# A change to a kernel

A Trainium2 kernel in raw Bass. Each change is traced through the code before it is run; then its result is given, and at the end why.

## The inputs

The reference program's inputs, by name, type and shape:

~~~text
L0_attn_a_resid: float32 [4, 1024, 256]
L0_attn_a_norm_w: float32 [256]
L0_attn_a_skip_w: float32 [512, 256]
L0_attn_a_in_w: float32 [512, 256]
L0_attn_a_conv_w: float32 [512, 4]
L0_attn_a_conv_b: float32 [512]
L0_attn_a_wd1: float32 [128, 512]
L0_attn_a_wd2: float32 [512, 128]
L0_attn_a_wd2_b: float32 [512]
L0_attn_a_wB: float32 [16, 512]
L0_attn_a_wC: float32 [16, 512]
L0_attn_a_A_log: float32 [512, 16]
L0_attn_a_W_D: float32 [512]
L0_attn_a_out_w: float32 [256, 512]
L0_attn_b_Wq: float32 [256, 256]
L0_attn_b_Wk: float32 [256, 256]
L0_attn_b_Wv: float32 [256, 256]
L0_attn_b_Wu: float32 [256, 256]
L0_attn_b_Wo: float32 [256, 256]
L0_ffn_W_q: float32 [256, 128]
L0_ffn_keys: float32 [2, 64, 64]
L0_ffn_down_embed: float32 [512, 256]
L0_ffn_up_embed: float32 [512, 256]
L0_ffn_gate_w: float32 [256, 1024]
L0_ffn_up_w: float32 [256, 1024]
L0_ffn_down_w: float32 [1024, 256]
~~~

## The kernel

This version passes the check below. Parts that the changes do not touch are left out, as marked.

~~~python
from contextlib import ExitStack
import numpy as np
import concourse.bass as bass
from concourse import mybir
FP32 = mybir.dt.float32
FP32R = mybir.dt.float32r
BF16 = mybir.dt.bfloat16
ALU = mybir.AluOpType
ACT = mybir.ActivationFunctionType
AX = mybir.AxisListType
P = 128
BATCH, SEQ, D = 4, 1024, 256
TOKENS = BATCH * SEQ
CHUNK = 512
CHUNKS = TOKENS // CHUNK
TILES = CHUNK // P
KD = D // P
E, N, R, TAPS = 512, 16, 128, 4
KE = E // P
EPS = 1e-5
EXP_LN_SET = "natural_log_exp_and_others"
# ... lines 22 to 25 left out
class Chain:
    def __init__(self, eng, sem):
        self.eng, self.sem, self.base, self.k = eng, sem, 0, 0
    def link(self, ins):
        self.k += 1
        ins.then_inc(self.sem, 1)
        self.eng.wait_ge(self.sem, self.base + self.k)
    def enter(self, i, steps):
        self.outer, self.steps = self.base + self.k, steps
        self.base, self.k = self.outer + i * steps, 0
    def leave(self, times):
        assert self.k == self.steps, f"{self.k} links in the loop's body"
        self.base, self.k = self.outer + times * self.steps, 0
def in_time(ap):
    return ap.rearrange("x (b p h) -> x b h p", b=2, h=2)
# ... lines 41 to 44 left out
def mamba(nc, res, dram, shared, norms):
# ... lines 46 to 48 left out
    with ctx:
        def sb(name, shape, dt=FP32):
            return ctx.enter_context(nc.sbuf_tensor("m_" + name, shape, dt))
        def sem(name):
            return ctx.enter_context(nc.semaphore("m_" + name))
        def ps(name, shape):
            return ctx.enter_context(nc.psum_tensor("m_" + name, shape, FP32))
        early = shared.high[:, 1, :].rearrange("p (m d e) -> p m d e", m=2, d=KD)
# ... lines 57 to 69 left out
        ident = shared.ident
# ... lines 71 to 73 left out
        mhalf = sb("mhalf", [P, 2, TILES])
        nothing = sb("nothing", [P, KE, TAPS - 1])
        pause = sb("pause", [P, 2])
        stats = sb("stats", [P, TILES, 6])
        mv = sb("mv", [P, 2, TILES, 2])
# ... lines 79 to 89 left out
        gate = [blocks(shared.even[:, 1, :]), sb("gate", [P, TILES, E])[:, :, :]]
# ... lines 91 to 120 left out
        dve_own, act_own, pool_own = sem("dve_own"), sem("act_own"), sem("pool_own")
# ... lines 122 to 192 left out
        FETCH, PARTS = SECOND_LAST + C_RING, PIECES * KE
# ... lines 194 to 830 left out
        self.turned = sb("turned", [P, KE * TAPS * P + KE * (TAPS - 1 + CHUNK)])
# ... lines 832 to 834 left out
        self.zs = nc.alloc_sbuf_tensor_at("zs", [P, 2, KD, CHUNK], FP32R, offset=at_z)
        self.late = sb("late", [P, KD * P + 2 * 2 * KEYS])
        self.ident = sb("ident", [P, P])
        self.wq = self.late[:, 0:KD * P].rearrange("p (k w) -> p k w", k=KD)
        self.keyz = self.late[:, KD * P:].rearrange("p (t h k) -> p t h k", t=2, h=2)
        self.QT = self.turned[:, 0:CHUNKS * CHUNK].rearrange("p (c t) -> p c t", c=CHUNKS)
class Between:
    def __init__(self, nc, sb):
        at = nc.sbuf_base
        self.SW = sb("SW", [P, 2, TILES * TOP * KEYS])
        self.z = nc.alloc_sbuf_tensor_at("z_att", [P, 2, KD, SEQ], FP32R, offset=at)
        self.zn = sb("zns", [P, 2, TILES, D])
class Norms:
    def __init__(self, sb):
        self.mv = sb("mv", [P, CHUNKS * TILES, 2])
        self.var = sb("var", [P, CHUNKS * TILES])
        self.inv = sb("inv", [P, CHUNKS * TILES, 1])
def token_statistics(nc, own, norms, res, stats, mv4, pause, c):
    for j in range(TILES):
        last = nc.vector.bn_stats(stats[:, j, :], res[:, TILES * c + j, :])
    own.link(last)
    nc.vector.memset(pause[:, 0:1], 0.0)
    for j in range(TILES):
# ... lines 858 to 866 stand in the diff
            return ctx.enter_context(nc.sbuf_tensor(f"{name}_{what}", shape, dt))
        def sem(what):
            return ctx.enter_context(nc.semaphore(f"{name}_{what}"))
        def ps(what, shape):
            return ctx.enter_context(nc.psum_tensor(f"{name}_{what}", shape, FP32))
# ... lines 872 to 878 stand in the diff
        qs = sb("qs", [P, 2, CHUNK // 2])
# ... lines 880 to 885 left out
        S, W = (between.SW[:, i, :].rearrange("p (j a b) -> p j a b", j=TILES, a=TOP) for i in range(2))
        zq = W[:, 0:2, :, :].rearrange("p j a b -> p (j a b)").rearrange("p (j d) -> p j d", j=TILES)
        zT = W[:, 2:4, :, :].rearrange("p j a b -> p (j a b)").rearrange("p (k t) -> p k t", k=KD)
        csum = sb("csum", [P, TILES])
        sil = sb("sil", [P, 2, CHUNK])
        prod = between.zn[:, 1, :, :].rearrange("p j d -> p (j d)").rearrange("p (i t) -> p i t", i=2)
        H = [sb("H_hi", [P, KM, CHUNK], FP32R), sb("H_lo", [P, KM, CHUNK], FP32R)]
        psG, psU, psX, psO = (ps(s, [P, 2, CHUNK]) for s in ("psG", "psU", "psX", "psO"))
        zn_ready, turn_full, zhi_ready, z_ready = sem("zn_ready"), sem("turn_full"), sem("zhi_ready"), sem("z_ready")
        zq_ready, turnq_full, zT_ready = sem("zq_ready"), sem("turnq_full"), sem("zT_ready")
        q_full, QT_ready = sem("q_full"), sem("QT_ready")
        var_ready, inv_ready = sem("var_ready"), sem("inv_ready")
# ... lines 898 to 902 left out
        out_full, out_free = sem("out_full"), sem("out_free")
        dve_own, pool_own = sem("dve_own"), sem("pool_own")
        w_low = sem("w_low") if first else None
        SPREAD = [P, TILES, TOP, KEYS]
# ... lines 907 to 913 stand in the diff
        block = ctx.enter_context(nc.Block())
        if first:
# ... lines 916 to 931 left out
        def _(pool):
            own = Chain(pool, pool_own)
            def inverse(k, count):
                at = slice(TILES * k, TILES * (k + 1))
                pool.wait_ge(var_ready, count)
                pool.tensor_tensor(norms.inv[:, at, 0], norms.var[:, at], mhalf[:, 0:TILES], ALU.pow).then_inc(inv_ready, 1)
            def chunk(c, n=None, meanwhile=None):
                pool.wait_ge(Rt_ready, c + 1)
                for b in range(2):
                    pool.tensor_tensor(S[:, 2 * b:2 * b + 2, :, :],
# ... lines 942 to 948 stand in the diff
                pool.tensor_tensor(W[:, :, :, :], ex[:, :, 0:TOP].unsqueeze(3).to_broadcast(SPREAD),
                                   ex[:, :, TOP:TOP + KEYS].unsqueeze(2).to_broadcast(SPREAD),
                                   ALU.mult).then_inc(SW_ready, 1)
            def low(i):
                for part in range(KE):
                    at = slice(CHUNK * part, CHUNK * (part + 1))
# ... lines 955 to 958 left out
            if first:
# ... lines 960 to 968 left out
                with pool.Fori(3, 5) as c:
                    chunk(c, c - 1)
                with pool.Fori(5, CHUNKS) as c:
# ... lines 972 to 982 stand in the diff
        @block.tensor
        def _(pe):
# ... lines 985 to 993 left out
            def turned(out, x):
                for k in range(KD):
                    for j in range(TILES):
                        last = nc.tensor.transpose(out[:, k, j * P:(j + 1) * P], x[:, j, k * P:(k + 1) * P], ident[:, :])
                return last
            def asked(out, x):
                for k in range(KD):
                    last = nc.tensor.matmul(out, wq[:, k, :], x[:, k, :], start=k == 0, stop=k == KD - 1)
                return last
# ... lines 1003 to 1009 stand in the diff
                    return [((slice(None), m, k, slice(None)), (slice(None), k, slice(None))) for k in range(KD)]
                pe.wait_ge(g_free, KM * c + i + 1)
                split_mm(psG[:, i % 2, :], upper, z, column(2 * i if i < KH else KH + i)).then_inc(g_full, 1)
# ... lines 1013 to 1023 left out
            def chunk(c, more, n=None):
                pe.wait_ge(z_ready, c + 1)
                start = first and isinstance(c, int) and c == 0
                for i in range(KM):
# ... lines 1028 to 1030 left out
                    if i == 0:
                        pe.wait_ge(qs_ready, c + 1)
                        for b in range(2):
                            for t in range(2):
                                last = nc.tensor.matmul(psX[:, 0, (2 * b + t) * P:(2 * b + t + 1) * P],
                                                        qs[:, t, b * P:(b + 1) * P],
                                                        keyz[:, t, :, :].rearrange("p h k -> p (h k)"),
# ... lines 1038 to 1048 stand in the diff
                for i in range(2):
                    pe.wait_ge(out_free, 2 * c + i + 1)
                    for h in range(2):
# ... lines 1052 to 1058 left out
                        if first and not more and j < 2:
                            pe.wait_ge(next_zn, j + 1)
                            turned((psX, psG)[j], (zn, next_zn_half)[j]).then_inc(next_turned, 1)
# ... lines 1062 to 1064 left out
            if first:
                chunk(0, True)
                with pe.Fori(1, 5) as c:
                    chunk(c, True, c - 1)
# ... lines 1069 to 1083 stand in the diff
            chunk(CHUNKS - 1, False)
        @block.scalar
        def _(act):
            pairs = QT[:, :, :].rearrange("x (t s) (u w) -> x t (s u) w", t=2, u=2)
            def prepare(c, asked):
                if asked is not None:
                    act.wait_ge(QT_ready, asked)
                nc.scalar.activation(qs[:, :, :], pairs[:, :, c, :], ACT.Copy).then_inc(qs_ready, 1)
# ... lines 1092 to 1094 left out
            def keep(k, ps):
                nc.scalar.activation(in_time(QT[:, k, :]), ps.rearrange("x (b h p) -> x b h p", b=2, h=2),
                                     ACT.Copy).then_inc(QT_ready, 1)
# ... lines 1098 to 1100 left out
            def chunk(c, more, n=None, k=None):
                for i in range(KM):
                    act.wait_ge(g_full, KM * c + i + 1)
                    act.wait_ge(u_free, KM * c + i + 1)
                    nc.scalar.activation(sil[:, i % 2, :], psG[:, i % 2, :], ACT.Silu).then_inc(g_free, 1)
                    if i > 0:
                        high(c, i - 1)
                    if i == 0:
                        act.wait_ge(route_full, c + 1)
# ... lines 1110 to 1122 stand in the diff
                        whole = shared.turned[:, 2 * KD * 2 * D:2 * KD * 4 * D].rearrange("p (k w) -> p k w", k=KD)
                        nc.scalar.activation(shared.ws[:, 0, :, :], whole, ACT.Copy).then_inc(ws_high, 1)
                high(c, KM - 1)
                if first and not more:
                    for half, ps in enumerate((psX, psG)):
                        act.wait_ge(next_turned, half + 1)
# ... lines 1129 to 1135 stand in the diff
                chunk(0, True)
                with act.Fori(0, 2) as b:
                    chunk(2 * b + 1, True, 2 * b, b + 2)
                    chunk(2 * b + 2, True, 2 * b + 1, b + 6)
# ... lines 1140 to 1154 stand in the diff
                chunk(6, True)
            chunk(CHUNKS - 1, False)
        @block.vector
        def _(dve):
            own = Chain(dve, dve_own)
            nc.vector.memset(pause[:, 1:2], 0.0).then_inc(g_free, 2)
            nc.vector.memset(pause[:, 2:3], 0.0).then_inc(u_free, 2)
            nc.vector.memset(pause[:, 3:4], 0.0).then_inc(out_free, 2)
            nc.vector.memset(pause[:, 4:5], 0.0).then_inc(lo_ready, 2)
            def normalise(to, c):
                for j in range(TILES):
                    i = TILES * c + j
                    last = nc.vector.tensor_scalar(to[:, j, :], res[:, i, :], norms.mv[:, i, 0:1],
                                                   norms.inv[:, i, 0:1], ALU.subtract, ALU.mult)
                return last
            def statistics(k):
                own.link(token_statistics(nc, own, norms, res, stats, mv4, pause, k))
# ... lines 1172 to 1184 stand in the diff
                dve.wait_ge(Rt_ready, c + 1)
                nc.vector.memset(pause[:, 0:1], 0.0)
# ... lines 1187 to 1211 left out
            def coefficients(c):
# ... lines 1213 to 1221 left out
                nc.vector.tensor_scalar(edge, edge, 1.0, None, ALU.add).then_inc(C_ready, 1)
            def product(c, i):
# ... lines 1224 to 1226 left out
                nc.vector.tensor_tensor(prod[:, i % 2, :], psU[:, i % 2, :], sil[:, i % 2, :],
                                        ALU.mult).then_inc(u_free, 1)
            def low(c, i):
# ... lines 1230 to 1236 stand in the diff
                        low(c, i - 1)
                    if i == 0:
# ... lines 1239 to 1244 stand in the diff
                        nc.vector.tensor_scalar(norms.var[:, 0:SEQ_TILES], norms.mv[:, 0:SEQ_TILES, 1], EPS, None,
                                                ALU.add).then_inc(next_var, 1)
                    if i == KH + 1 and more:
                        normalise(zn, c + 1).then_inc(zn_ready, 1)
# ... lines 1249 to 1251 left out
                if first and not more:
# ... lines 1253 to 1261 left out
                    for half, ps in enumerate((psX, psG)):
                        dve.wait_ge(next_high, half + 1)
                        at = slice(half * CHUNK, (half + 1) * CHUNK)
                        nc.vector.tensor_tensor(between.z[:, 1, :, at], ps[:, :, :],
                                                between.z[:, 0, :, at].bitcast(FP32), ALU.subtract)
                for i in range(2):
                    dve.wait_ge(out_full, 2 * c + i + 1)
                    x = res[:, :, :].rearrange("p (s h) d -> p s (h d)", h=2)[:, 2 * c + i, :]
# ... lines 1270 to 1281 stand in the diff
                    question(2, 0, 1)
                def start_third():
# ... lines 1284 to 1292 left out
                chunk(4, True)
                with dve.Fori(5, CHUNKS - 1) as c:
                    own.enter(c - 5, 9)
# ... lines 1296 to 1315 stand in the diff
HEADS, HD = 16, 16
SEQ_TILES = SEQ // P
Q_SCALE = 0.25
def attention(nc, res, dram, norms, shared, between):
    ctx = ExitStack()
    with ctx:
        def sb(what, shape, dt=FP32):
            return ctx.enter_context(nc.sbuf_tensor("a_" + what, shape, dt))
        def sem(what):
            return ctx.enter_context(nc.semaphore("a_" + what))
# ... lines 1326 to 1328 left out
        KV_COLUMNS, Q_COLUMNS, U_COLUMNS = 0, 2 * D, 3 * D
        wo = sb("wo", [P, KD, D])
        ident = shared.ident
        same_head = sb("same_head", [P, P])
        mhalf = sb("mhalf", [P, TILES, HEADS])
        pause = sb("pause", [P, 6])
        stats = sb("stats", [P, TILES, 6])
        mv4 = sb("mv4", [P, TILES, 2])
        zn = between.zn[:, :, :, :].rearrange("p h j d -> p (h j) d")
        z = [between.z[:, part, :, :] for part in range(2)]
        kv = sb("kv", [P, SEQ_TILES, 2 * D])
        qT = shared.z[:, :, :, :].rearrange("p a k t -> p (a k t)").rearrange("p (k t) -> p k t", k=KD)
        kvh = sb("kvh", [P, KD, P])
        square = sb("square", [P, SEQ_TILES, D])
# ... lines 1343 to 1348 stand in the diff
        acc = ps("acc", [P, 2, CHUNK])
        ou = ps("ou", [P, TILES, 2 * D])
        w_o, const_ready = sem("w_o"), sem("const_ready")
        turn_full, z_high, z_low = sem("turn_full"), sem("z_high"), sem("z_low")
        var_ready, inv_ready, zn_ready = sem("var_ready"), sem("inv_ready"), sem("zn_ready")
        ring_full, ring_free = sem("ring_full"), sem("ring_free")
        acc_full, kvh_ready, ou_full, ou_free = sem("acc_full"), sem("kvh_ready"), sem("ou_full"), sem("ou_free")
# ... lines 1356 to 1362 stand in the diff
        assert FIRST_Q == KV + SEQ_TILES
        def start(b):
            return FIRST + JOBS * b
# ... lines 1366 to 1370 left out
        def _(pool):
# ... lines 1372 to 1377 left out
            pool.affine_select(out=blocks, in_=blocks, compare_op=ALU.is_ge, fill=0.0, base=HD - 1,
                               pattern=[[HD, P // HD], [0, HD]], channel_multiplier=-1).then_inc(const_ready, 1)
            def inverse_norms(b):
                for h in range(HALVES):
# ... lines 1382 to 1394 stand in the diff
                terms = [(a[i], b[j]) for a, b in terms for i, j in ((0, 0), (0, 1), (1, 0))]
                for n, (a, b) in enumerate(terms):
                    last = nc.tensor.matmul(out, a, b, start=n == 0, stop=n == len(terms) - 1)
# ... lines 1398 to 1433 stand in the diff
                    for g in range(KD):
                        i = KD * half + g
                        pe.wait_ge(ring_free, first + i - 1)
                        at = Q_COLUMNS + g * P
                        split_mm(ring[:, i % 2, :], [([m[:, k, at:at + P] for m in w],
                                                      [x[:, k, half * CHUNK:(half + 1) * CHUNK] for x in z])
                                                     for k in range(KD)]).then_inc(ring_full, 1)
            def heads_out(b, half):
                for t in range(TILES * half, TILES * (half + 1)):
                    j = t % TILES
                    pe.wait_ge(ou_free, SEQ_TILES * b + t + 1)
                    split_mm(ou[:, j, D:], [([x[:, k, t * P:(t + 1) * P] for x in z],
                                             [m[:, k, U_COLUMNS:U_COLUMNS + D] for m in w]) for k in range(KD)])
                    if t == 0:
                        pe.wait_ge(ring_free, start(b))
                        pe.wait_ge(kvh_ready, b + 1)
                    for g in range(KD):
# ... lines 1451 to 1466 stand in the diff
                    for h in range(2):
                        for g in range(KD):
                            last = nc.tensor.matmul(acc[:, i, h * D:(h + 1) * D],
# ... lines 1470 to 1475 stand in the diff
            with pe.Fori(0, BATCH - 1) as b:
# ... lines 1477 to 1497 stand in the diff
                    act.wait_ge(ring_full, first + j + 1)
                    nc.scalar.activation(kv[:, j, 0:D], ring[:, j % 2, 0:D], ACT.Relu, scale=Q_SCALE)
                    nc.scalar.activation(kv[:, j, D:], ring[:, j % 2, D:], ACT.Copy).then_inc(ring_free, 1)
            def queries(first):
                for half in range(HALVES):
                    for g in range(KD):
                        i = KD * half + g
                        act.wait_ge(ring_full, first + i + 1)
                        nc.scalar.activation(qT[:, g, half * CHUNK:(half + 1) * CHUNK], ring[:, i % 2, :], ACT.Relu,
                                             scale=Q_SCALE).then_inc(ring_free, 1)
            def heads_out(b, half):
                for t in range(TILES * half, TILES * (half + 1)):
                    act.wait_ge(ou_full, SEQ_TILES * b + t + 1)
                    nc.scalar.activation(square[:, t, :], ou[:, t % TILES, 0:D], ACT.Square).then_inc(square_ready, 1)
                    nc.scalar.activation(su[:, t, :], ou[:, t % TILES, D:], ACT.Silu).then_inc(su_ready, 1)
            def back(first):
                for i in range(2):
                    act.wait_ge(ring_full, first + i + 1)
                    nc.scalar.activation(ogT[:, 2 * i:2 * i + 2, :].rearrange("p h d -> p (h d)"), ring[:, i, :],
                                         ACT.Copy).then_inc(ring_free, 1)
            keys_values(KV)
            queries(FIRST_Q)
            with act.Fori(0, BATCH - 1) as b:
# ... lines 1521 to 1523 left out
                keys_values(start(b) + KV)
                back(start(b) + BACK[0])
                queries(start(b) + Q)
# ... lines 1527 to 1534 stand in the diff
            nc.vector.memset(pause[:, 2:3], 0.0).then_inc(out_free, 2)
            nc.vector.memset(pause[:, 3:4], 0.0).then_inc(ou_free, TILES)
            def normalise(n):
                dve.wait_ge(inv_ready, n)
                for half in range(HALVES):
                    for j in range(TILES * half, TILES * (half + 1)):
                        i = SEQ_TILES * n + j
                        last = nc.vector.tensor_scalar(zn[:, j, :], res[:, i, :], norms.mv[:, i, 0:1],
                                                       norms.inv[:, i, 0:1], ALU.subtract, ALU.mult)
                    last.then_inc(zn_ready, 1)
            def low_z(n, half):
# ... lines 1546 to 1616 stand in the diff
            return ctx.enter_context(nc.sbuf_tensor(name, shape, dt))
        res = sb("res", [P, TOKENS // P, D])
        shared, norms = Shared(nc, sb), Norms(sb)
# ... lines 1620 to 1666 left out
~~~

## The check

Each version is built for the chip and then run in the instruction-level simulator with its race detector on. The run must end, and the outputs must be finite and agree with the reference within bounds. A version can fail by a data race, a semaphore race, a deadlock, NaN or inf, wrong values, a read of memory that it has not written, or a refusal by the build. The simulator fills memory that was never written with NaN and refuses most reads of bytes that still belong to an earlier tile.

## Change 1, to the kernel above

~~~diff
--- before.py
+++ after.py
@@ -858,9 +858,9 @@
         last = nc.vector.bn_aggr(mv4[:, j, :], stats[:, j, :])
     own.link(last)
     return nc.vector.tensor_copy(norms.mv[:, :, :].rearrange("p (c j) v -> p c j v", j=TILES)[:, c, :, :], mv4[:, :, :])
+ASKED_FIRST, LATE_TILES = (CHUNKS // 2, 0), slice(TILES * 5, TILES * CHUNKS)
 def ffn(nc, res, dram, name, shared, between, norms, first, out=None):
     ASKED = {1: 2, 2: 6, 3: 3, 4: 7} if first else {0: 1, 1: 5, 2: 2, 3: 6, 4: 3, 5: 7}
-    Q0, Z0 = (0, 0) if first else (2, 1)
     ctx = ExitStack()
     with ctx:
         def sb(what, shape, dt=FP32):
@@ -872,7 +872,7 @@
         keyz, ident, wq, QT = shared.keyz, shared.ident, shared.wq, shared.QT
         z = [shared.zs[:, part, :, :] for part in range(2)]
         pause = sb("pause", [P, 5])
-        mhalf = sb("mhalf", [P, SEQ_TILES])
+        mhalf = sb("mhalf", [P, 3 * TILES])
         stats = sb("stats", [P, TILES, 6])
         mv4 = sb("mv4", [P, TILES, 2])
         zn = between.zn[:, 0, :, :]
@@ -907,7 +907,7 @@
         next_zn_half = between.zn[:, 1, :, :]
         def tile(t):
             return Rt[:, :, t, :, :]
-        stored = sem("stored")
+        stored = sem("stored") if out is not None else None
         if first:
             ws_whole, ws_high, next_var, next_inv = sem("ws_whole"), sem("ws_high"), sem("next_var"), sem("next_inv")
             next_zn, next_turned, next_high = sem("next_zn"), sem("next_turned"), sem("next_high")
@@ -942,7 +942,7 @@
                                        Rt[:, b, 0, :, 0:TOP].unsqueeze(3).to_broadcast([P, 2, TOP, KEYS]),
                                        Rt[:, b, 1, :, :].unsqueeze(2).to_broadcast([P, 2, TOP, KEYS]), ALU.add)
                 if n is not None:
-                    pool.wait_ge(q_full, Q0 + n + 1)
+                    pool.wait_ge(q_full, n + 1)
                 if meanwhile is not None:
                     meanwhile(2)
                 pool.wait_ge(ex_ready, c + 1)
@@ -972,11 +972,14 @@
                     chunk(c)
                 pool.wait_ge(next_var, 1)
                 at = slice(0, SEQ_TILES)
-                pool.tensor_tensor(norms.inv[:, at, 0], norms.var[:, at], mhalf[:, :], ALU.pow).then_inc(next_inv, 1)
+                pool.tensor_tensor(norms.inv[:, at, 0], norms.var[:, at], mhalf[:, 0:SEQ_TILES],
+                                   ALU.pow).then_inc(next_inv, 1)
             else:
-                for k in (0, 4, 1, 5, 2, 6, 3, 7):
-                    inverse(k, 1)
-                with pool.Fori(0, 6) as c:
+                chunk(0, 0)
+                pool.wait_ge(var_ready, 1)
+                pool.tensor_tensor(norms.inv[:, LATE_TILES, 0], norms.var[:, LATE_TILES], mhalf[:, :],
+                                   ALU.pow).then_inc(inv_ready, 1)
+                with pool.Fori(1, 6) as c:
                     chunk(c, c)
                 with pool.Fori(6, CHUNKS) as c:
                     chunk(c)
@@ -1003,7 +1006,7 @@
             def turn(c, n):
                 pe.wait_ge(zn_ready, c)
                 if n is not None:
-                    pe.wait_ge(QT_ready, Q0 + n + 1)
+                    pe.wait_ge(QT_ready, n + 1)
                 turned(psX, zn).then_inc(turn_full, 1)
             def hidden(c, i):
                 def column(m):
@@ -1038,11 +1041,11 @@
                                                         start=True, stop=True)
                         last.then_inc(route_full, 1)
                     if i == 1 and n is not None:
-                        pe.wait_ge(zq_ready, Q0 + n + 1)
+                        pe.wait_ge(zq_ready, n + 1)
                         pe.wait_ge(Rt_ready, c + 1)
                         turned(psX, zq).then_inc(turnq_full, 1)
                     if i == 3 and n is not None:
-                        pe.wait_ge(zT_ready, Q0 + n + 1)
+                        pe.wait_ge(zT_ready, n + 1)
                         asked(psX[:, 0, :], zT).then_inc(q_full, 1)
                 if start:
                     pe.wait_ge(w_low, 3)
@@ -1069,15 +1072,6 @@
                 with pe.Fori(5, CHUNKS - 1) as c:
                     chunk(c, True)
             else:
-                pe.wait_ge(zq_ready, 1)
-                turned(psX, zn).then_inc(turnq_full, 1)
-                pe.wait_ge(zq_ready, 2)
-                turned(psU, zq).then_inc(turnq_full, 1)
-                pe.wait_ge(zT_ready, 1)
-                asked(psG[:, 0, :], zT).then_inc(q_full, 1)
-                pe.wait_ge(zT_ready, 2)
-                asked(psG[:, 1, :], prod).then_inc(q_full, 1)
-                pe.wait_ge(QT_ready, 2)
                 with pe.Fori(0, 6) as c:
                     chunk(c, True, c)
                 chunk(6, True)
@@ -1110,13 +1104,13 @@
                         nc.scalar.activation(Rt[:, :, :, :, :].rearrange("p b t h k -> p (b t h k)"), psX[:, 0, :],
                                              ACT.Copy).then_inc(Rt_ready, 1)
                     if i == 2 and k is not None:
-                        act.wait_ge(turnq_full, Q0 + n + 1)
+                        act.wait_ge(turnq_full, n + 1)
                         nc.scalar.activation(zT, psX[:, :, :], ACT.Copy).then_inc(zT_ready, 1)
                     if i == 3:
                         act.wait_ge(dif_ready, c + 1)
                         nc.scalar.activation(ex[:, :, :], ex[:, :, :], ACT.Exp).then_inc(exp_ready, 1)
                     if i == 4 and k is not None:
-                        act.wait_ge(q_full, Q0 + n + 1)
+                        act.wait_ge(q_full, n + 1)
                         keep(k, psX[:, 0, :])
                     if i == 6 and first and not more:
                         act.wait_ge(ws_whole, 16)
@@ -1129,7 +1123,7 @@
                         nc.scalar.activation(between.z[:, 0, :, half * CHUNK:(half + 1) * CHUNK], ps[:, :, :],
                                              ACT.Copy).then_inc(next_high, 1)
                 if more:
-                    prepare(c + 1, None if k is None else Q0 + n + 1)
+                    prepare(c + 1, None if k is None else n + 1)
                     high_z(c + 1)
             if first:
                 prepare(0, None)
@@ -1140,15 +1134,7 @@
                 with act.Fori(5, CHUNKS - 1) as c:
                     chunk(c, True)
             else:
-                act.wait_ge(turnq_full, 1)
-                nc.scalar.activation(zT, psX[:, :, :], ACT.Copy).then_inc(zT_ready, 1)
-                nc.scalar.activation(z[0][:, :, :], psX[:, :, :], ACT.Copy).then_inc(zhi_ready, 1)
-                act.wait_ge(turnq_full, 2)
-                nc.scalar.activation(prod[:, :, :], psU[:, :, :], ACT.Copy).then_inc(zT_ready, 1)
-                for i in range(2):
-                    act.wait_ge(q_full, i + 1)
-                    keep(4 * i, psG[:, i, :])
-                prepare(0, Q0)
+                prepare(0, None)
                 with act.Fori(0, 3) as b:
                     chunk(2 * b, True, 2 * b, b + 1)
                     chunk(2 * b + 1, True, 2 * b + 1, b + 5)
@@ -1172,13 +1158,14 @@
                 per_chunk = norms.var[:, :].rearrange("p (c j) -> p c j", j=TILES)
                 nc.vector.tensor_scalar(per_chunk[:, k, :], mv4[:, :, 1], EPS, None, ALU.add).then_inc(var_ready, 1)
             def question(k, n, inverses):
-                dve.wait_ge(inv_ready, inverses)
-                if not (isinstance(n, int) and n + Q0 == 0):
-                    dve.wait_ge(turnq_full, Q0 + n)
+                if inverses is not None:
+                    dve.wait_ge(inv_ready, inverses)
+                if not (isinstance(n, int) and n == 0):
+                    dve.wait_ge(turnq_full, n)
                 normalise(zq, k).then_inc(zq_ready, 1)
-                dve.wait_ge(zq_ready, Q0 + n + 1)
+                dve.wait_ge(zq_ready, n + 1)
             def low_z(c):
-                dve.wait_ge(zhi_ready, c + Z0)
+                dve.wait_ge(zhi_ready, c)
                 nc.vector.tensor_tensor(z[1][:, :, :], psX[:, :, :], z[0][:, :, :].bitcast(FP32),
                                         ALU.subtract).then_inc(z_ready, 1)
             def highest(c):
@@ -1230,7 +1217,7 @@
                 dve.wait_ge(hi_ready, KM * c + i + 1)
                 nc.vector.tensor_tensor(H[1][:, i, :], prod[:, i % 2, :], H[0][:, i, :].bitcast(FP32),
                                         ALU.subtract).then_inc(lo_ready, 1)
-            def chunk(c, more, prepare=None):
+            def chunk(c, more, prepare=None, early=None):
                 for i in range(KM):
                     product(c, i)
                     if i > 0:
@@ -1239,6 +1226,8 @@
                         highest(c)
                     if i == 3:
                         normalise_softmax(c)
+                        if early is not None:
+                            early()
                     if i == KH - 2:
                         coefficients(c)
                     if i == KH and first and not more:
@@ -1270,12 +1259,12 @@
                     nc.vector.tensor_tensor(x, x, psO[:, i, :], ALU.add).then_inc(out_free, 1)
                     if i == 0 and more:
                         low_z(c + 1)
-                if first:
+                if first and more:
                     dve.wait_ge(out_free, 2 * c + 4)
                     nc.vector.memset(pause[:, 0:1], 0.0)
                     token_statistics(nc, own, norms, res, stats, mv4, pause, c)
+            nc.vector.memset(pause[:, 0:1], 0.0).then_inc(z_ready, 1)
             if first:
-                nc.vector.memset(pause[:, 0:1], 0.0).then_inc(z_ready, 1)
                 def start_second():
                     statistics(2)
                     statistics(3)
@@ -1296,20 +1285,16 @@
                     chunk(c, True)
                     own.leave(CHUNKS - 6)
             else:
-                nc.vector.tensor_scalar(norms.var[:, :], norms.mv[:, :, 1], EPS, None, ALU.add).then_inc(var_ready, 1)
-                dve.wait_ge(inv_ready, 1)
-                normalise(zn, 0).then_inc(zq_ready, 1)
-                dve.wait_ge(inv_ready, 2)
-                normalise(zq, 4).then_inc(zq_ready, 1)
-                low_z(0)
-                question(1, 0, 3)
-                dve.wait_ge(q_full, 2)
-                with dve.Fori(0, 2) as b:
-                    own.enter(b, 2 * 7)
-                    chunk(2 * b, True, lambda: question(b + 5, 2 * b + 1, CHUNKS))
-                    chunk(2 * b + 1, True, lambda: question(b + 2, 2 * b + 2, CHUNKS))
-                    own.leave(2)
-                chunk(4, True, lambda: question(7, 5, CHUNKS))
+                def late_statistics():
+                    own.link(token_statistics(nc, own, norms, res, stats, mv4, pause, CHUNKS - 1))
+                    nc.vector.tensor_scalar(norms.var[:, LATE_TILES], norms.mv[:, LATE_TILES, 1], EPS, None,
+                                            ALU.add).then_inc(var_ready, 1)
+                question(1, 0, None)
+                chunk(0, True, lambda: question(5, 1, 1), late_statistics)
+                chunk(1, True, lambda: question(2, 2, None))
+                chunk(2, True, lambda: question(6, 3, None))
+                chunk(3, True, lambda: question(3, 4, None))
+                chunk(4, True, lambda: question(7, 5, None))
                 chunk(5, True)
                 chunk(6, True)
             chunk(CHUNKS - 1, False)
@@ -1343,6 +1328,7 @@
         su = sb("su", [P, SEQ_TILES, D])
         ssq = sb("ssq", [P, SEQ_TILES, HEADS])
         rinv = sb("rinv", [P, SEQ_TILES, HEADS])
+        root = sb("root", [P, TILES, HEADS])
         og = sb("og", [P, SEQ_TILES, D])
         ogT = sb("ogT", [P, TILES, D])
         ring = ps("ring", [P, 2, CHUNK])
@@ -1356,7 +1342,11 @@
         square_ready, su_ready, ssq_ready, rinv_ready, og_ready = (sem(s) for s in (
             "square_ready", "su_ready", "ssq_ready", "rinv_ready", "og_ready"))
         out_full, out_free = sem("out_full"), sem("out_free")
+        next_zT, next_asked, root_ready = sem("next_zT"), sem("next_asked"), sem("root_ready")
         dve_own, pool_own = sem("dve_own"), sem("pool_own")
+        TURNS = SEQ // CHUNK * KD * BATCH
+        zT = [kv[:, KD * i:KD * (i + 1), :] for i in range(2)]
+        EARLY = slice(0, TILES * 5)
         FIRST_Q, FIRST = 8, 12
         KV, BACK, Q, JOBS = 0, (8, 14), 10, 16
         HALVES = SEQ // CHUNK
@@ -1382,13 +1372,19 @@
                     pool.wait_ge(ssq_ready, HALVES * b + h + 1)
                     at = slice(TILES * h, TILES * (h + 1))
                     pool.tensor_tensor(rinv[:, at, :], ssq[:, at, :], mhalf[:, :, :], ALU.pow).then_inc(rinv_ready, 1)
-            pool.wait_ge(var_ready, 1)
             for n in range(1, BATCH):
+                pool.wait_ge(var_ready, 1 if n < BATCH - 1 else 2)
                 at = slice(SEQ_TILES * n, SEQ_TILES * (n + 1))
                 pool.tensor_tensor(norms.inv[:, at, 0], norms.var[:, at], mhalf[:, 0, 0:SEQ_TILES],
                                    ALU.pow).then_inc(inv_ready, 1)
-            with pool.Fori(0, BATCH) as b:
+            with pool.Fori(0, BATCH - 1) as b:
                 inverse_norms(b)
+            pool.wait_ge(var_ready, 3)
+            pool.tensor_tensor(norms.inv[:, EARLY, 0], norms.var[:, EARLY],
+                               mhalf[:, :, :].rearrange("p j h -> p (j h)")[:, EARLY], ALU.pow).then_inc(inv_ready, 1)
+            for t in range(TILES):
+                pool.wait_ge(ssq_ready, HALVES * (BATCH - 1) + t + 1)
+                pool.tensor_tensor(rinv[:, t, :], ssq[:, t, :], mhalf[:, t, :], ALU.pow).then_inc(rinv_ready, 1)
         @block.tensor
         def _(pe):
             def split_mm(out, terms):
@@ -1398,36 +1394,38 @@
                 return last
             def turn(n, half, first):
                 pe.wait_ge(zn_ready, HALVES * n + half + 1)
+                if half == 1:
+                    pe.wait_ge(out_free, 2 * HALVES * (n - 1) + 2)
                 for k in range(KD):
-                    if half == 1:
-                        pe.wait_ge(z_low, KD * HALVES * n + k + 1)
-                    elif not (isinstance(n, int) and n == 0):
+                    if half == 0:
                         pe.wait_ge(ring_free, first - 1 + k)
                     for j in range(TILES):
-                        last = nc.tensor.transpose(ring[:, k, j * P:(j + 1) * P],
+                        last = nc.tensor.transpose((ring, acc)[half][:, k, j * P:(j + 1) * P],
                                                    zn[:, TILES * half + j, k * P:(k + 1) * P], ident[:, :])
                     last.then_inc(turn_full, 1)
             def heads_kv(n, first, j):
                 pe.wait_ge(ring_free, first + j + 1)
-                if j == 0 and not (isinstance(n, int) and n == 0):
-                    pe.wait_ge(out_free, 2 * HALVES * (n - 1) + 2)
+                if j == 0:
+                    pe.wait_ge(z_low, KD * HALVES * (n + 1))
                 for g in range(KD):
                     last = nc.tensor.matmul(acc[:, g, 0:P], kv[:, j, g * P:(g + 1) * P],
                                             kv[:, j, D + g * P:D + (g + 1) * P], start=j == 0,
                                             stop=j == SEQ_TILES - 1)
                 if j == SEQ_TILES - 1:
                     last.then_inc(acc_full, 1)
-            def keys_values(n, first):
+            def keys_values(n, first, behind=None):
                 for j in range(SEQ_TILES):
-                    if j < 2:
-                        pe.wait_ge(z_low, KD * HALVES * n + KD + j + 1)
-                    else:
+                    if j == 0:
+                        pe.wait_ge(z_low, KD * HALVES * n + KD)
+                    elif j > 1:
                         pe.wait_ge(ring_free, first + j - 1)
                     split_mm(ring[:, j % 2, :], [([x[:, k, j * P:(j + 1) * P] for x in z],
                                                   [m[:, k, KV_COLUMNS:KV_COLUMNS + 2 * D] for m in w])
                                                  for k in range(KD)]).then_inc(ring_full, 1)
                     if j > 0:
                         heads_kv(n, first, j - 1)
+                if behind is not None:
+                    behind()
                 heads_kv(n, first, SEQ_TILES - 1)
             def queries(first):
                 for half in range(HALVES):
@@ -1451,16 +1449,16 @@
                         last = nc.tensor.matmul(ou[:, j, g * P:(g + 1) * P], qT[:, g, t * P:(t + 1) * P],
                                                 kvh[:, g, :], start=True, stop=True)
                     last.then_inc(ou_full, 1)
+            def output_turn(b, half, i, first):
+                pe.wait_ge(ring_free, first + i - 1)
+                for h in range(2):
+                    t = TILES * half + 2 * i + h
+                    pe.wait_ge(og_ready, SEQ_TILES * b + t + 1)
+                    for g in range(KD):
+                        last = nc.tensor.transpose(ring[:, i, (2 * h + g) * P:(2 * h + g + 1) * P],
+                                                   og[:, t, g * P:(g + 1) * P], ident[:, :])
+                last.then_inc(ring_full, 1)
             def output(b, half, first):
-                for i in range(2):
-                    pe.wait_ge(ring_free, first + i - 1)
-                    for h in range(2):
-                        t = TILES * half + 2 * i + h
-                        pe.wait_ge(og_ready, SEQ_TILES * b + t + 1)
-                        for g in range(KD):
-                            last = nc.tensor.transpose(ring[:, i, (2 * h + g) * P:(2 * h + g + 1) * P],
-                                                       og[:, t, g * P:(g + 1) * P], ident[:, :])
-                    last.then_inc(ring_full, 1)
                 for i in range(2):
                     pe.wait_ge(ring_free, first + i + 1)
                     pe.wait_ge(out_free, 2 * HALVES * b + 2 * half + i + 1)
@@ -1470,6 +1468,20 @@
                                                     ogT[:, 2 * i + h, g * P:(g + 1) * P], wo[:, g, :],
                                                     start=g == 0, stop=g == KD - 1)
                     last.then_inc(out_full, 1)
+            def next_turn(i, to):
+                pe.wait_ge(zn_ready, HALVES * BATCH + i + 1)
+                for k in range(KD):
+                    for j in range(TILES):
+                        last = nc.tensor.transpose(to[:, k, j * P:(j + 1) * P],
+                                                   zn[:, TILES * i + j, k * P:(k + 1) * P], ident[:, :])
+                last.then_inc(turn_full, 1)
+            def next_query(i):
+                pe.wait_ge(next_zT, i + 1)
+                pe.wait_ge(ou_free, SEQ_TILES * BATCH + i + 1)
+                for k in range(KD):
+                    last = nc.tensor.matmul(ou[:, i, :], shared.wq[:, k, :], zT[i][:, k, :], start=k == 0,
+                                            stop=k == KD - 1)
+                last.then_inc(next_asked, 1)
             keys_values(0, KV)
             queries(FIRST_Q)
             pe.wait_ge(w_o, 16)
@@ -1477,21 +1489,37 @@
                 for half in range(HALVES):
                     heads_out(b, half)
                     turn(b + 1, half, start(b))
-                keys_values(b + 1, start(b) + KV)
+                keys_values(b + 1, start(b) + KV, lambda: output_turn(b, 0, 0, start(b) + BACK[0]))
+                output_turn(b, 0, 1, start(b) + BACK[0])
                 pe.wait_ge(kvh_ready, b + 2)
                 output(b, 0, start(b) + BACK[0])
                 queries(start(b) + Q)
+                for i in range(2):
+                    output_turn(b, 1, i, start(b) + BACK[1])
                 output(b, 1, start(b) + BACK[1])
-            for half in range(HALVES):
-                heads_out(BATCH - 1, half)
-            for half in range(HALVES):
-                output(BATCH - 1, half, start(BATCH - 1) + 2 * half)
+            b, first = BATCH - 1, start(BATCH - 1)
+            heads_out(b, 0)
+            pe.wait_ge(ring_free, first)
+            next_turn(0, ring)
+            heads_out(b, 1)
+            pe.wait_ge(out_free, 2 * HALVES * b + 2)
+            next_turn(1, acc)
+            pe.wait_ge(next_zT, 1)
+            output_turn(b, 0, 0, first)
+            next_query(0)
+            output_turn(b, 0, 1, first)
+            next_query(1)
+            pe.wait_ge(z_low, TURNS + 1)
+            output(b, 0, first)
+            for i in range(2):
+                output_turn(b, 1, i, first + 2)
+            output(b, 1, first + 2)
         @block.scalar
         def _(act):
             def turned(n, half):
                 for k in range(KD):
                     act.wait_ge(turn_full, KD * (HALVES * n + half) + k + 1)
-                    nc.scalar.activation(z[0][:, k, half * CHUNK:(half + 1) * CHUNK], ring[:, k, :],
+                    nc.scalar.activation(z[0][:, k, half * CHUNK:(half + 1) * CHUNK], (ring, acc)[half][:, k, :],
                                          ACT.Copy).then_inc(z_high, 1)
             def keys_values(first):
                 for j in range(SEQ_TILES):
@@ -1527,8 +1555,21 @@
                 back(start(b) + BACK[1])
             for half in range(HALVES):
                 heads_out(BATCH - 1, half)
-            for half in range(HALVES):
-                back(start(BATCH - 1) + 2 * half)
+            act.wait_ge(turn_full, TURNS + 2)
+            nc.scalar.activation(shared.zs[:, 0, :, :], acc[:, :, :], ACT.Copy).then_inc(z_high, 1)
+            nc.scalar.preload_act_table_set(EXP_LN_SET)
+            late = slice(TILES, SEQ_TILES)
+            act.wait_ge(ssq_ready, HALVES * (BATCH - 1) + TILES + 1)
+            nc.scalar.activation(rinv[:, late, :], ssq[:, late, :], ACT.Ln).then_inc(root_ready, 1)
+            act.wait_ge(root_ready, 1)
+            nc.scalar.activation(rinv[:, late, :], rinv[:, late, :], ACT.Exp, scale=-0.5).then_inc(root_ready, 1)
+            back(start(BATCH - 1))
+            nc.scalar.preload_act_table(ACT.Silu)
+            for i, k in enumerate(ASKED_FIRST):
+                act.wait_ge(next_asked, i + 1)
+                nc.scalar.activation(in_time(shared.QT[:, k, :]), ou[:, i, :].rearrange("x (b h p) -> x b h p", b=2, h=2),
+                                     ACT.Copy)
+            back(start(BATCH - 1) + 2)
         @block.vector
         def _(dve):
             own = Chain(dve, dve_own)
@@ -1546,71 +1587,112 @@
                 for k in range(KD):
                     dve.wait_ge(z_high, KD * (HALVES * n + half) + k + 1)
                     at = slice(half * CHUNK, (half + 1) * CHUNK)
-                    nc.vector.tensor_tensor(z[1][:, k, at], ring[:, k, :], z[0][:, k, at].bitcast(FP32),
+                    nc.vector.tensor_tensor(z[1][:, k, at], (ring, acc)[half][:, k, :], z[0][:, k, at].bitcast(FP32),
                                             ALU.subtract).then_inc(z_low, 1)
             def keep_kv(n):
                 dve.wait_ge(acc_full, n + 1)
                 for g in range(KD):
                     last = nc.vector.tensor_tensor(kvh[:, g, :], acc[:, g, 0:P], same_head[:, :], ALU.mult)
                 last.then_inc(kvh_ready, 1)
-            def square_sums(b, half):
-                at = slice(TILES * half, TILES * (half + 1))
-                for t in range(TILES * half, TILES * (half + 1)):
-                    dve.wait_ge(square_ready, SEQ_TILES * b + t + 1)
-                    last = nc.vector.reduce_sum(ssq[:, t, :], square[:, t, :].rearrange("p (h w) -> p h w", w=HD),
-                                                AX.X)
-                own.link(last)
+            def square_sums(t, at):
+                own.link(t)
                 nc.vector.tensor_scalar(ssq[:, at, :], ssq[:, at, :], 1.0 / HD, 1e-24, ALU.mult,
                                         ALU.max).then_inc(ssq_ready, 1)
-            def gate(b, half):
+            def gate(b, t):
+                dve.wait_ge(su_ready, SEQ_TILES * b + t + 1)
+                nc.vector.tensor_tensor(og[:, t, :], su[:, t, :], ou[:, t % TILES, 0:D], ALU.mult).then_inc(ou_free, 1)
+                dve.wait_ge(square_ready, SEQ_TILES * b + t + 1)
+                return nc.vector.reduce_sum(ssq[:, t, :], square[:, t, :].rearrange("p (h w) -> p h w", w=HD), AX.X)
+            def gates(b, half):
                 for t in range(TILES * half, TILES * (half + 1)):
-                    dve.wait_ge(su_ready, SEQ_TILES * b + t + 1)
-                    nc.vector.tensor_tensor(og[:, t, :], su[:, t, :], ou[:, t % TILES, 0:D],
-                                            ALU.mult).then_inc(ou_free, 1)
+                    last = gate(b, t)
+                square_sums(last, slice(TILES * half, TILES * (half + 1)))
+            def scaled(t):
+                o = og[:, t, :].rearrange("p (h w) -> p h w", w=HD)
+                nc.vector.tensor_tensor(o, o, rinv[:, t, :].unsqueeze(2).to_broadcast([P, HEADS, HD]),
+                                        ALU.mult).then_inc(og_ready, 1)
             def scale(b, half):
                 dve.wait_ge(rinv_ready, HALVES * b + half + 1)
                 dve.wait_ge(ou_free, SEQ_TILES * b + TILES * (half + 2))
                 for t in range(TILES * half, TILES * (half + 1)):
-                    o = og[:, t, :].rearrange("p (h w) -> p h w", w=HD)
-                    nc.vector.tensor_tensor(o, o, rinv[:, t, :].unsqueeze(2).to_broadcast([P, HEADS, HD]),
-                                            ALU.mult).then_inc(og_ready, 1)
-            def add_output(b, half):
+                    scaled(t)
+            def add_output(b, half, last=False):
                 for i in range(2):
                     dve.wait_ge(out_full, 2 * HALVES * b + 2 * half + i + 1)
                     x = res[:, :, :].rearrange("p (s h) d -> p s (h d)", h=2)[:, TILES * b + 2 * half + i, :]
                     nc.vector.tensor_tensor(x, x, acc[:, i, :], ALU.add).then_inc(out_free, 1)
+                if last:
+                    return None
                 dve.wait_ge(out_free, 2 * HALVES * b + 2 * half + 4)
                 nc.vector.memset(pause[:, 0:1], 0.0)
-                token_statistics(nc, own, norms, res, stats, mv4, pause, HALVES * b + half)
-            def sequence(b, behind):
+                return token_statistics(nc, own, norms, res, stats, mv4, pause, HALVES * b + half)
+            def sequence(b):
                 for half in range(HALVES):
-                    square_sums(b, half)
-                    gate(b, half)
-                    if behind > 0:
-                        low_z(b + 1, half)
+                    gates(b, half)
+                    low_z(b + 1, half)
                 scale(b, 0)
                 scale(b, 1)
-                if behind > 0:
-                    keep_kv(b + 1)
+                keep_kv(b + 1)
+            def next_normalise():
+                dve.wait_ge(inv_ready, BATCH)
+                for half, k in enumerate(ASKED_FIRST):
+                    for j in range(TILES):
+                        i = TILES * k + j
+                        last = nc.vector.tensor_scalar(zn[:, TILES * half + j, :], res[:, i, :], norms.mv[:, i, 0:1],
+                                                       norms.inv[:, i, 0:1], ALU.subtract, ALU.mult)
+                    last.then_inc(zn_ready, 1)
+            def keep_next():
+                dve.wait_ge(z_high, TURNS + 1)
+                nc.vector.tensor_copy(zT[1], acc[:, :, :]).then_inc(next_zT, 1)
+                nc.vector.tensor_tensor(shared.zs[:, 1, :, :], acc[:, :, :], shared.zs[:, 0, :, :].bitcast(FP32),
+                                        ALU.subtract).then_inc(z_low, 1)
+            def last_sequence(b):
+                for t in range(TILES):
+                    square_sums(gate(b, t), slice(t, t + 1))
+                dve.wait_ge(turn_full, TURNS + 1)
+                nc.vector.tensor_copy(zT[0], ring[:, :, :]).then_inc(next_zT, 1)
+                gates(b, 1)
+                dve.wait_ge(ou_free, SEQ_TILES * (b + 1) + TILES)
+                for t in range(TILES):
+                    if t == TILES - 1:
+                        keep_next()
+                    dve.wait_ge(rinv_ready, HALVES * b + t + 1)
+                    scaled(t)
+                late = slice(TILES, SEQ_TILES)
+                dve.wait_ge(root_ready, 2)
+                own.link(nc.vector.tensor_tensor(root[:, :, :], ssq[:, late, :], rinv[:, late, :], ALU.mult))
+                own.link(nc.vector.scalar_tensor_tensor(root[:, :, :], root[:, :, :], -0.5, rinv[:, late, :],
+                                                        ALU.mult, ALU.mult))
+                own.link(nc.vector.scalar_tensor_tensor(rinv[:, late, :], root[:, :, :], 1.5, rinv[:, late, :],
+                                                        ALU.add, ALU.mult))
+                for t in range(TILES, SEQ_TILES):
+                    scaled(t)
                 add_output(b, 0)
-                if behind > 1:
-                    normalise(b + 2)
-                add_output(b, 1)
+                add_output(b, 1, True)
             nc.vector.memset(pause[:, 0:1], 0.0).then_inc(z_low, KD * HALVES)
             nc.vector.memset(pause[:, 1:2], 0.0).then_inc(turn_full, KD * HALVES)
             nc.vector.memset(pause[:, 4:5], 0.0).then_inc(z_high, KD * HALVES)
             nc.vector.memset(pause[:, 5:6], 0.0).then_inc(zn_ready, HALVES)
-            nc.vector.tensor_scalar(norms.var[:, SEQ_TILES:], norms.mv[:, SEQ_TILES:, 1], EPS, None,
-                                    ALU.add).then_inc(var_ready, 1)
+            for at in (slice(SEQ_TILES, SEQ_TILES * (BATCH - 1)), slice(SEQ_TILES * (BATCH - 1), None)):
+                if at.stop is None:
+                    own.link(token_statistics(nc, own, norms, res, stats, mv4, pause, CHUNKS - 1))
+                nc.vector.tensor_scalar(norms.var[:, at], norms.mv[:, at, 1], EPS, None, ALU.add).then_inc(var_ready, 1)
             normalise(1)
             dve.wait_ge(const_ready, 1)
             keep_kv(0)
             with dve.Fori(0, BATCH - 2) as b:
                 own.enter(b, 6)
-                sequence(b, 2)
+                sequence(b)
+                add_output(b, 0)
+                normalise(b + 2)
+                add_output(b, 1)
                 own.leave(BATCH - 2)
-            sequence(BATCH - 2, 1)
-            sequence(BATCH - 1, 0)
+            sequence(BATCH - 2)
+            own.link(add_output(BATCH - 2, 0))
+            nc.vector.tensor_scalar(norms.var[:, EARLY], norms.mv[:, EARLY, 1], EPS, None, ALU.add).then_inc(var_ready, 1)
+            add_output(BATCH - 2, 1)
+            next_normalise()
+            last_sequence(BATCH - 1)
 def program(nc, dram, out):
     with ExitStack() as ctx:
         def sb(name, shape, dt=FP32):
~~~

### Trace

1. Hunks in order.
- `ASKED_FIRST` = (4, 0), `LATE_TILES` = 20:32; `Q0`, `Z0` go.
- ffn `mhalf` grows to 12 columns; `stored` exists only with `out`.
- Pool, PE and ACT waits drop `Q0`. The second ffn loses its prologue (psX, psU, psG, zT, prod, QT 0 and 4, z[0]) with its waits.
- ffn DVE: `question`, `low_z`, `early`, statistics only `if first and more`, `z_ready` primed in both, `late_statistics`.
- Attention: new `root`, `next_zT`, `next_asked`, `root_ready`, `TURNS` = 16, `zT` inside `kv`, `EARLY` = 0:20.
- Attention Pool: three `var_ready` levels, `inv[EARLY]`, per-tile `rinv`.
- Attention PE: half 1 turns into `acc`; `output_turn`, `next_turn`, `next_query` (into `ou`).
- Attention ACT: writes `shared.zs[:, 0]`, `rinv[late]`, `shared.QT`.
- Attention DVE: `gate` merged with the sums, `next_normalise`, `keep_next`, `last_sequence`.

2. Second ffn counts. DVE raises `zq_ready` in question n = 0..5 for k = 1, 5, 2, 6, 3, 7, matching ACT's `b + 1`, `b + 5`. PE in chunk c waits `zq_ready` c+1; `turn` waits `QT_ready` n+1, raised by `keep`. `low_z(c+1)` waits `zhi_ready` c+1, from `high_z(c+1)`, the first increment now. `z_ready` is primed 1 for chunk 0. `question(5, 1, 1)` needs `inv_ready` 1, from Pool after `var_ready` 1, from `late_statistics` at i == 3. Where `prepare` is called inside `chunk` is left out. `mhalf[:, :]` has 12 columns against 12 tiles; its fill is left out.

3. Deferred statistics. The first ffn skips chunk 7; attention computes it before `var_ready` 2, and Pool waits for 2 at n = 3. Can `wait_ge(var_ready, 2)` be met by another increment? All three come from VectorE, and the third lies behind `normalise(3)`, which waits `inv_ready` 3. `inv[EARLY]` needs chunks 0 to 4: chunk 4 is `add_output(2, 0)`, linked before the `var` write. Chunk 5's new `mv`, from `add_output(2, 1)`, is read only in the ffn. `next_normalise` waits `inv_ready` 4 = BATCH and reads tiles 16–19 and 0–3, inside 0:20. Old readers of `inv[8:20]`, `normalise(1)` and `normalise(2)`, precede `var_ready` 3. Link count in the loop body: two in `gates`, two per `add_output`, total 6, equal to `own.enter(b, 6)`.

4. `acc` as turn target. `turn(b+1, 1)` waits `out_free` 4b+2: b = 0 gives 2, the priming; b = 2 gives 10, after `add_output(1, 1)`. `keep_kv(b)` read `acc` earlier; `heads_out` waited `kvh_ready` b+1 at t == 0. `heads_kv` j == 0 waits `z_low` 4(n+1): n = 0 gives 4 (primed), n = 3 gives 16, covering DVE's reads and, through `z_high`, ACT's. `keys_values` j == 0 waits `z_low` 4n+2, both ring banks. For j ≥ 4 it reads half 1 of z, behind the `heads_kv` wait issued at j = 1. No gap here.

5. `output_turn` inside `keys_values`. For b = 0: `behind` waits `ring_free` 19 and `og_ready` 1, 2. `ring_free` after job q reads q+1, as `heads_kv` waits `first + j + 1`; 19 frees job 18, bank 0. `og_ready` comes from `scale`, before `keep_kv(1)` on DVE, so no cycle. Then `heads_kv` 7 waits 20, and `output_turn(0, 0, 1)` waits 20 for bank 1. ACT's `back(20)` waits `ring_full` 21, 22. The counts agree.

6. Tail on ring and acc. first = 60. `next_turn(0, ring)` follows `ring_free` 60 and `zn_ready` 9 (2 primed + 6 + 1). `turn_full` reaches 17, DVE copies `zT[0]`, PE waits `next_zT` 1 before `output_turn` rewrites ring. `next_turn(1, acc)` follows `out_free` 14; ACT waits `turn_full` 18, DVE waits `z_high` 17, and PE waits `z_low` 17 before `output`. `kv` was last read by `heads_kv(3)` and PE work up to `turn_full` 17 follows it; the Trainium skill, TensorE: Matmul & The Clock Gate, states that matmuls complete in program order. Shapes: [P, 2, 512] on both sides of each copy.

7. `next_query` into `ou`. `ou[:, i, :]` is 512 fp32, one bank. It waits `ou_free` 33+i: 4 primed plus tile 28+i+1, the gate of tile t = 4+i, which waited `su_ready`. ACT's Square read of that bank comes before the Silu, and the gate's bank use follows `su_ready` as before. ACT then waits `next_asked`. `shared.wq` lies in `late`; who loads it for the second ffn and when is left out. `QT` aliases `turned`, which held attention weights read up to `heads_out(3, 1)`, earlier on PE than `next_query`. Dtypes of `wq` and `kv` are both plain fp32.

8. `zn` overwritten by `next_normalise`. Its last PE readers are `turn(3, 0/1)`; DVE passed `low_z(3, 1)` on `z_high` 16, which follows `turn_full` 16.

9. `shared.zs[:, 0]` written by ACT. Does `zs` alias `qT` (`shared.z`, line for `at_z` left out)? If so, its readers `heads_out(3, 1)` precede `turn_full` 18 on PE, which closes it. The dtype is FP32R under the name `zs`, written as the ffn wrote `z[0]`, `z[1]`.

10. Same-engine neighbours. `gate` writes `og`; `scaled` follows `ou_free` 36 = 4+32. `ssq[t]` reduce is linked. `ssq_ready`: 6 before, 7–10 per tile, 11 for half 1; ACT waits 11, Pool 7–10. `rinv_ready` 7–10 matches `HALVES * b + t + 1`. ACT writes `rinv[4:8]`, last read by `scale(2, 1)`, before `ssq_ready` 11. Exp waits `root_ready` 1. DVE waits 2. In `keep_next`, `zs[:, 0]` is covered by `z_high` 17. Merged `gate` waits `su_ready` then `square_ready`; ACT raises both in order. Does the next sequence's Square overwrite `square[t]` before DVE's `reduce_sum`, now placed after `ou_free`? Square for b+1 needs `ou_full`, behind `kvh_ready` b+2, raised by `keep_kv` after the linked reduce. Closed by that chain.

11. Values of the refinement. With s = `ssq`, r = `rinv` ≈ s^-0.5: first `root` = s·r ≈ √s; then `root` = (root·−0.5)·r = −0.5·s·r²; then r = (root + 1.5)·r. That is Newton's r(1.5 − 0.5·s·r²), correct. At s = 1e-24, Ln gives −55.3, Exp gives 1e12, all finite. The Trainium skill, ScalarE: Activation LUTs, lists exp and ln together in that set, and Copy in every set.

12. Cycles in the tail. PE `output_turn(3, 0, 0)` needs `og_ready` 25, 26, from `scaled(0)`, `scaled(1)`, before `keep_next`. `keep_next` needs `z_high` 17, from ACT after its `heads_out`. `output_turn(3, 0, 1)` waits `ring_free` 60 and `og_ready` 28. ACT's `back(60)` precedes its `next_asked` waits and needs only those turns. `output_turn(3, 1, i)` waits `ring_free` 61, 62, the copies of jobs 60 and 61. `ogT` is rewritten by `back(62)` after `ring_full` 63, behind `output(3, 0)` on PE. No cycle appears.

13. Space and build. `root` adds 256 bytes and `mhalf` 16; three semaphores come, one goes. `preload_act_table_set` and `preload_act_table` are builder calls; the Trainium skill does not say what they accept, though `EXP_LN_SET` stands in the passing code. The QT copies carry no increment and rely on the end of the block before the next ffn reads them.

14. Weighing. No printed line yields a fault: counts, banks and the Newton step agree. The riskiest new access is `output(3, 0)` writing `acc` after the turn, closed by `pe.wait_ge(z_low, TURNS + 1)`. Remaining doubt lies in unseen lines: the load of `wq`, the `mhalf` fill and space. The forecast is a pass.

Verdict before the run: it passes the check (chance of passing: 66 in 100).

### Result

The version passed the check. It also gave the right result on a Trainium2 chip.

## Why change 1 passed

A near version failed with a data race:

~~~text
PsumBankConflict: PSUM bank conflict (core 0): Activation READ(a_acc) and the earlier DVE READ(a_acc) both use PSUM bank 2, partitions 0-31, and nothing orders them: the earlier instruction is DVE instruction #1638 and engine Activation is only synchronized with DVE instructions through #1637.
Prior Instruction I-15129 : DVE TensorCopy wait:S[a_next_turned]>=2 out=[dt.float32@a_kv_set+1024:[[4096, 128], [1, 1024]]] in=[dt.float32@a_acc_set:[[1024, 128], [1, 1024]]]  update:S[a_next_zT]++1
[cut]
~~~

From that version to this one (the hunks that bear on the fault; 7 others are left out):

~~~diff
--- before.py
+++ after.py
@@ -1557,12 +1556,12 @@
             for half in range(HALVES):
                 heads_out(BATCH - 1, half)
+            act.wait_ge(turn_full, TURNS + 2)
+            nc.scalar.activation(shared.zs[:, 0, :, :], acc[:, :, :], ACT.Copy).then_inc(z_high, 1)
             nc.scalar.preload_act_table_set(EXP_LN_SET)
-            own = Chain(act, act_own)
             late = slice(TILES, SEQ_TILES)
             act.wait_ge(ssq_ready, HALVES * (BATCH - 1) + TILES + 1)
-            own.link(nc.scalar.activation(rinv[:, late, :], ssq[:, late, :], ACT.Ln))
+            nc.scalar.activation(rinv[:, late, :], ssq[:, late, :], ACT.Ln).then_inc(root_ready, 1)
+            act.wait_ge(root_ready, 1)
             nc.scalar.activation(rinv[:, late, :], rinv[:, late, :], ACT.Exp, scale=-0.5).then_inc(root_ready, 1)
-            act.wait_ge(next_turned, 2)
-            nc.scalar.activation(shared.zs[:, 0, :, :], acc[:, :, :], ACT.Copy).then_inc(next_high, 1)
             back(start(BATCH - 1))
             nc.scalar.preload_act_table(ACT.Silu)
@@ -1642,22 +1641,24 @@
                         last = nc.vector.tensor_scalar(zn[:, TILES * half + j, :], res[:, i, :], norms.mv[:, i, 0:1],
                                                        norms.inv[:, i, 0:1], ALU.subtract, ALU.mult)
-                    last.then_inc(next_zn, 1)
+                    last.then_inc(zn_ready, 1)
+            def keep_next():
+                dve.wait_ge(z_high, TURNS + 1)
+                nc.vector.tensor_copy(zT[1], acc[:, :, :]).then_inc(next_zT, 1)
+                nc.vector.tensor_tensor(shared.zs[:, 1, :, :], acc[:, :, :], shared.zs[:, 0, :, :].bitcast(FP32),
+                                        ALU.subtract).then_inc(z_low, 1)
             def last_sequence(b):
                 for t in range(TILES):
                     square_sums(gate(b, t), slice(t, t + 1))
-                dve.wait_ge(next_turned, 1)
+                dve.wait_ge(turn_full, TURNS + 1)
                 nc.vector.tensor_copy(zT[0], ring[:, :, :]).then_inc(next_zT, 1)
                 gates(b, 1)
-                dve.wait_ge(next_turned, 2)
-                nc.vector.tensor_copy(zT[1], acc[:, :, :]).then_inc(next_zT, 1)
                 dve.wait_ge(ou_free, SEQ_TILES * (b + 1) + TILES)
                 for t in range(TILES):
+                    if t == TILES - 1:
+                        keep_next()
                     dve.wait_ge(rinv_ready, HALVES * b + t + 1)
                     scaled(t)
-                dve.wait_ge(next_high, 1)
-                nc.vector.tensor_tensor(shared.zs[:, 1, :, :], acc[:, :, :], shared.zs[:, 0, :, :].bitcast(FP32),
-                                        ALU.subtract).then_inc(next_low, 1)
                 late = slice(TILES, SEQ_TILES)
-                dve.wait_ge(root_ready, 1)
+                dve.wait_ge(root_ready, 2)
                 own.link(nc.vector.tensor_tensor(root[:, :, :], ssq[:, late, :], rinv[:, late, :], ALU.mult))
                 own.link(nc.vector.scalar_tensor_tensor(root[:, :, :], root[:, :, :], -0.5, rinv[:, late, :],
~~~

The weakest place is the tail of attention, where `next_turn(1, acc)` leaves transposes in `acc` for two engines to read. The rule comes from the Trainium skill, PSUM — Partial Sum Buffer: two engines on one bank and quadrant at once collide, even when both only read. The message agrees with it.

In the near version neither reader waited for the other; the wait next to each read was on the turn alone: `dve.wait_ge(next_turned, 2)` before `tensor_copy(zT[1], acc[:, :, :])`, and `act.wait_ge(next_turned, 2)` before the copy into `shared.zs[:, 0, :, :]`. The message's I-15129 is that DVE copy: it waits `next_turned>=2`, writes `kv` at 1024 (2 × 512, the start of `zT[1]`) and raises `next_zT`. The Activation instruction is cut off, but the `zs` copy is the only printed ACT read of `acc` after the sequences' `turned` reads. ACT's earlier `ssq_ready` wait reaches DVE only up to the instruction before that DVE copy, which fits the message's #1637. `dve.wait_ge(next_high, 1)` came later and protected only the subtraction.

Both copies stand in the passing version, now in a chain. ACT waits `turn_full` `TURNS + 2` = 18 and copies with `.then_inc(z_high, 1)`. `keep_next` opens with `dve.wait_ge(z_high, TURNS + 1)` = 17, ahead of both DVE reads. `z_high` holds 16 before that (4 primed, 4 for each of three sequences), so only this copy's completion meets the wait. `turned` and `low_z` order their reads of `acc` the same way.

The trace in hindsight. Step 6 decided it by tracing `turn_full` 18, `z_high` 17 and `z_low` 17 on `acc`. It did not name the read-against-read bank collision. Step 10 credited `z_high` 17 only with covering `zs[:, 0]`, and step 14 ranked the write by `output(3, 0)` as riskiest, whereas the near version broke on the two reads.

On recount, no step fails.

Steps 2, 7, 9 and 13 rested on lines or behaviour not printed: the place of `prepare`, the `mhalf` fill, the load of `wq`, the place of attention's weights in `turned` (which step 7 stated as fact), `at_z`, the preload calls and the end of the block. The passing check and the right result on the chip settle these, and the space doubt, for this run.

To carry over. When a change gives one bank and quadrant of a PSUM tensor a reader on ScalarE and another on VectorE, check that one reader is ordered after the other's completion. A shared wait on the TensorE producer orders neither against the other.
